# A change to a kernel

A Trainium2 kernel in Tile for eight cores. Each change is traced through the code before it is run; then its result is given, and at the end why.

## The inputs

From the reference program:

~~~python
kernel_name = 'mk_decoder_postln_d1_seqx_r4_5d1401'
~~~

The reference program's inputs, by name, type and shape, before any split over the cores:

~~~text
x: bfloat16 [32, 112, 256]
ctx_1024: bfloat16 [32, 375, 256]
L0_attn_Wq: bfloat16 [256, 256]
L0_attn_bq: bfloat16 [256]
L0_attn_Wk: bfloat16 [256, 256]
L0_attn_bk: bfloat16 [256]
L0_attn_Wv: bfloat16 [256, 256]
L0_attn_bv: bfloat16 [256]
L0_attn_Wo: bfloat16 [256, 256]
L0_attn_bo: bfloat16 [256]
L0_xattn_in_proj_weight: bfloat16 [768, 256]
L0_xattn_in_proj_bias: bfloat16 [768]
L0_xattn_out_proj_weight: bfloat16 [256, 256]
L0_xattn_out_proj_bias: bfloat16 [256]
L0_xattn_lambda_q1: bfloat16 [8]
L0_xattn_lambda_k1: bfloat16 [8]
L0_xattn_lambda_q2: bfloat16 [8]
L0_xattn_lambda_k2: bfloat16 [8]
L0_ffn_gate_w: bfloat16 [8, 256]
L0_ffn_w1: bfloat16 [8, 1024, 256]
L0_ffn_w2: bfloat16 [8, 256, 1024]
L0_ffn_w3: bfloat16 [8, 1024, 256]
~~~

## The kernel

This version passes the check below.

~~~python
import numpy as np
import concourse.bass as bass
import concourse.tile as tile
from concourse import mybir
from concourse.dve_ops import TENSOR_MUL_SAT
BF = mybir.dt.bfloat16
F32 = mybir.dt.float32
ALU = mybir.AluOpType
ACT = mybir.ActivationFunctionType
AX = mybir.AxisListType
NB, T, D, S = 4, 112, 256, 375
NT = NB * T
NS = NB * S
E, F = 8, 1024
EPS = 1e-5
def input_shard_spec():
    m = ("core_a", "core_b", "hbm")
    return {"x": (m, None, None), "ctx_1024": (m, None, None)}
def _const_table():
    t = np.zeros((128, 4 + 2 + 128 + 128), np.float32)
    r = np.arange(128)
    for j in range(4):
        t[:, j] = (r % 32) // 8 == j
    for j in range(2):
        t[:, 4 + j] = (r % 32) // 16 == j
    t[:, 6:134] = np.eye(128)
    t[:, 134:] = np.triu(np.ones((128, 128)), 1)
    return t
def kernel(tc, ins, outs):
    nc = tc.nc
    x, ctx = ins["x"], ins["ctx_1024"]
    out = outs[0]
    V, A, G, PE = nc.vector, nc.scalar, nc.gpsimd, nc.tensor
    with (
        tc.sbuf_pool(name="per", bufs=1) as sp,
        tc.sbuf_pool(name="wk", bufs=2) as wk,
    ):
        at_cm = tc.sbuf_pool(name="at", bufs=1)
        at = at_cm.__enter__()
        def tload(name, src, cols):
            t = at.tile([128, 2, cols], BF, name=name)
            nc.sync.dma_start_transpose(out=t[:], in_=src)
            return t
        xflat = x[:, :, :].flatten_outer_dims()
        cflat = ctx[:, :, :].flatten_outer_dims()
        xT = tload("xT", xflat, NT)
        WqT = tload("WqT", ins["L0_attn_Wq"][:, :], 256)
        WkT = tload("WkT", ins["L0_attn_Wk"][:, :], 256)
        WvT = tload("WvT", ins["L0_attn_Wv"][:, :], 256)
        ipT = tload("ipT", ins["L0_xattn_in_proj_weight"][:, :], 768)
        ctxT = at.tile([128, 2, 1504], BF, name="ctxT")
        nc.sync.dma_start_transpose(out=ctxT[:, :, 0:1488], in_=cflat[0:1488, :])
        WoT = tload("WoT", ins["L0_attn_Wo"][:, :], 256)
        ctail = tload("ctail", cflat[1484:1500, :], 16)
        opT = tload("opT", ins["L0_xattn_out_proj_weight"][:, :], 256)
        def expert(pool, e):
            ts = [pool.tile([128, *sh], BF, name=f"{n}T{e}") for n, sh in (("w1", (2, F)), ("w3", (2, F)), ("w2", (8, D)))]
            for t, n in zip(ts, ("w1", "w3", "w2")):
                nc.sync.dma_start_transpose(out=t[:], in_=ins["L0_ffn_" + n][e, :, :])
            return ts
        wT = [expert(sp, e) for e in range(E - 1)]
        table = nc.inline_tensor(_const_table())
        bcol = sp.tile([128, 4, 2], BF, name="bcol")
        ipb = ins["L0_xattn_in_proj_bias"]
        nc.scalar.dma_start(out=bcol[:, 0], in_=ins["L0_attn_bq"][:].rearrange("(g p) -> p g", p=128))
        nc.scalar.dma_start(out=bcol[:, 1], in_=ins["L0_attn_bk"][:].rearrange("(g p) -> p g", p=128))
        xn = at.tile([T, NB, D], BF, name="xn")
        nc.scalar.dma_start(out=xn[:], in_=x[:, :, :].rearrange("b t d -> t b d"))
        nc.scalar.dma_start(out=bcol[:, 2:4], in_=ipb[0:512].rearrange("(j g p) -> p j g", p=128, j=2))
        brow = sp.tile([128, 4, D], BF, name="brow")
        cmask = sp.tile([128, 6], F32, name="cmask")
        nc.gpsimd.dma_start(out=cmask[:], in_=table[:, 0:6])
        nc.gpsimd.dma_start(out=brow[:, 0], in_=ins["L0_attn_bv"][:].partition_broadcast(128))
        nc.gpsimd.dma_start(out=brow[:, 2], in_=ins["L0_attn_bo"][:].partition_broadcast(128))
        ident = sp.tile([128, 128], BF, name="ident")
        nc.gpsimd.dma_start(out=ident[:], in_=table[:, 6:134])
        nc.gpsimd.dma_start(out=brow[:, 1], in_=ipb[512:768].partition_broadcast(128))
        nc.gpsimd.dma_start(out=brow[:, 3], in_=ins["L0_xattn_out_proj_bias"][:].partition_broadcast(128))
        def fill(ap, v, eng=G):
            eng.memset(ap, v)
        bcf = sp.tile([128, 4, 2], F32, name="bcf")
        V.tensor_copy(bcf[:, 0:2], bcol[:, 0:2])
        V.tensor_copy(bcf[:, 2:4], bcol[:, 2:4])
        bkm = sp.tile([128, 2], F32, name="bkm")
        V.tensor_scalar(out=bkm[:], in0=cmask[:, 4:6], scalar1=bcf[:, 1, 1:2], scalar2=None, op0=ALU.mult)
        Vs = at.tile([T, NB, 16, 17], BF, name="Vs")
        Vc = at.tile([128, NB * 3, 16, 17], BF, name="Vc")
        NE = 6
        ebuf = [at.tile([128, 2 * 448 + 16], BF, name=f"eb{i}") for i in range(NE + 4)]
        qT = at.tile([128, 2, NT + 16], BF, name="qT")
        Kbd = at.tile([128, 2, 2, NT], BF, name="Kbd")
        KcT = at.tile([128, 2, 1504], BF, name="KcT")
        Qbd = at.tile([128, 2, 4, NT], BF, name="Qbd")
        xres = at.tile([T, NB, D], BF, name="xres")
        x1b = at.tile([T, NB, D], BF, name="x1b")
        x1r = at.tile([T, NB, D], BF, name="x1r")
        x1T = at.tile([128, 2, NT], BF, name="x1T")
        x2b = sp.tile([128, NB, D], BF, name="x2b")
        sid = sp.tile([128, NB, E], F32, name="sid")
        x2T = sp.tile([128, 2, NT], BF, name="x2T")
        gT = sp.tile([128, 2, E], BF, name="gT")
        rall = sp.tile([T, NB, 48], F32, name="rall")
        mhalf = sp.tile([T, 1], F32, name="mhalf")
        fill(mhalf[:], -0.5)
        one = sp.tile([T, 1], F32, name="one")
        fill(one[:], 1.0)
        eps = sp.tile([T, 1], F32, name="eps")
        fill(eps[:], EPS)
        fill(qT[:, :, NT:], 0.0)
        for i in range(NE + 4):
            fill(ebuf[i][:, 896:], 0.0)
        fill(Vs[:, :, :, 16:17], 1.0)
        fill(Vc[:, :, :, 16:17], 1.0)
        fill(KcT[:, :, 1500:], 0.0)
        fill(ctxT[:, :, 1500:], 0.0)
        fill(x2b[96:], 0.0)
        fill(sid[96:], 0.0)
        ones = sp.tile([T, 128], BF, name="ones")
        fill(ones[:], 1.0)
        iota = sp.tile([128, 2 * NT], mybir.dt.float16, name="iota")
        G.iota(iota[:], pattern=[[1, 2 * NT]], base=1, channel_multiplier=0, allow_small_or_imprecise_dtypes=True)
        for b in range(NB):
            G.tensor_tensor(out=xres[:, b], in0=xn[:, b], in1=brow[:T, 2], op=ALU.add)
        ectr = [0]
        def next_e():
            t = ebuf[ectr[0] % NE]
            ectr[0] += 1
            return t
        def ln_stats(r):
            st = wk.tile([T, 6], F32, name="st", bufs=4)
            mv = wk.tile([T, 2], F32, name="mv", bufs=4)
            rs = wk.tile([T, 1], F32, name="rs", bufs=4)
            V.bn_stats(out=st[:], in_=r)
            V.bn_aggr(out=mv[:], in_=st[:])
            V.tensor_scalar(out=mv[:, 1:2], in0=mv[:, 1:2], scalar1=EPS, scalar2=None, op0=ALU.add)
            G.tensor_tensor(out=rs[:], in0=mv[:, 1:2], in1=mhalf[:], op=ALU.pow)
            return mv, rs
        def ln(r, ob):
            ln_apply(r, ob, *ln_stats(r))
        def ln_apply(r, ob, mv, rs):
            V.tensor_scalar(out=ob, in0=r, scalar1=mv[:, 0:1], scalar2=rs[:, 0:1], op0=ALU.subtract, op1=ALU.mult)
        with tc.psum_pool(name="ps", bufs=1) as pp:
            edge = [0]
            def ms(shape, dt=F32):
                if edge[0]:
                    return wide(shape, dt)
                return pp.tile(shape, dt, name="x", bufs=2)
            def wide(shape, dt=F32):
                return pp.tile(shape, dt, name="sc", bufs=3)
            def sc():
                return pp.tile([128, 2, 512], F32, name="sc", bufs=3)
            def transpose_tokens(src, dst, al=None):
                pt = (al or ms)([128, 2, T], BF)
                for k in range(2):
                    PE.transpose(pt[:, k, :], src[:, k * 128:(k + 1) * 128], ident[:T, :T])
                V.tensor_copy(dst, pt[:])
            def warm(n):
                p = sc()
                for _ in range(n):
                    PE.matmul(p[:, 0, 0:448], wz[:, 0:128], wz[:], start=True, stop=True)
            wz = at.tile([128, 448], BF, name="wz")
            V.memset(wz[:], 0.0)
            warm(10)
            pq = sc()
            for g in range(2):
                for k in range(2):
                    PE.matmul(pq[:, g, 0:NT], WqT[:, k, g * 128:(g + 1) * 128], xT[:, k, :], start=k == 0, stop=k == 1)
            for g in range(2):
                A.activation(qT[:, g, 0:NT], pq[:, g, 0:NT], ACT.Identity, bias=bcf[:, 0, g:g + 1])
            pk = sc()
            for g in range(2):
                for k in range(2):
                    PE.matmul(pk[:, g, 0:NT], WkT[:, k, g * 128:(g + 1) * 128], xT[:, k, :], start=k == 0, stop=k == 1)
            V.scalar_tensor_tensor(
                out=Kbd[:, 0], in0=pk[:, 0, 0:NT].unsqueeze(1).broadcast_to([128, 2, NT]), scalar=bcf[:, 1, 0:1],
                in1=cmask[:, 4:6].unsqueeze(2).broadcast_to([128, 2, NT]), op0=ALU.add, op1=ALU.mult,
            )
            for i in range(2):
                A.activation(Kbd[:, 1, i], pk[:, 1, 0:NT], ACT.Identity, bias=bkm[:, i:i + 1], scale=cmask[:, 4 + i:5 + i])
            def self_scores(b):
                es = []
                for g in range(2):
                    for h2 in range(2):
                        if (g * 2 + h2) % 2 == 0:
                            e = ebuf[(b * 2 if b < 2 else NE + (b - 2) * 2) + g]
                        p = sc()
                        for q in range(2):
                            rows = slice(64 * h2 + 32 * q, 64 * h2 + 32 * q + 32)
                            PE.matmul(p[:, q, 0:224], qT[rows, g, b * T:b * T + 128], Kbd[rows, g, :, b * T:(b + 1) * T], start=True, stop=True)
                        A.activation(e[:T, h2 * 448:(h2 + 1) * 448].rearrange("p (q n) -> p q n", q=2), p[:T, :, 0:224], ACT.Exp, scale=1.0 / 16)
                    es.append(e)
                return es
            def out_proj(o, w, res, al=None, held=False):
                al = al or ms
                oT = wk.tile([128, 2, T], BF, name="oT", bufs=4)
                transpose_tokens(o, oT[:], al)
                yield 1
                p = al([T, D])
                for k in range(2):
                    PE.matmul(p[:], oT[:, k, :], w[:, k, :], start=k == 0, stop=k == 1 and not held)
                if held:
                    PE.matmul(p[:], ident[:T, :T], res, start=False, stop=True)
                    return p
                r = wk.tile([T, D], F32, name="r", bufs=4)
                V.tensor_tensor(out=r[:], in0=p[:], in1=res, op=ALU.add)
                return r
            def self_av(b, es):
                o = at.tile([T, D], BF, name=f"os{b}")
                av = pp.tile([128, 16, 17], F32, name="x", bufs=2)
                first = True
                for g in range(2):
                    for blk in range(4):
                        for j in range(2):
                            h = g * 8 + blk * 2 + j
                            off = blk * 224 + j * 112
                            PE.matmul(av[:, h], es[g][:T, off:off + 128], Vs[:, b, h, :], start=first, stop=True, skip_group_check=True)
                            first = False
                V.reciprocal(rall[:, b, 32:48], av[:T, :, 16])
                V.tensor_tensor(
                    out=o[:].rearrange("p (h d) -> p h d", d=16), in0=av[:T, :, 0:16],
                    in1=rall[:, b, 32:48].unsqueeze(2).broadcast_to([T, 16, 16]), op=ALU.mult,
                )
                return o
            def self_out(b, o, al=None):
                r = yield from out_proj(o[:], WoT, xres[:, b], al)
                mv, rs = ln_stats(r[:])
                yield -3
                ln_apply(r[:], x1b[:, b], mv, rs)
                yield 1
                transpose_tokens(x1b[:, b], x1T[:, :, b * T:(b + 1) * T], al)
                G.tensor_tensor(out=x1r[:, b], in0=x1b[:, b], in1=brow[:T, 3], op=ALU.add)
                yield 1
                p = (al or ms)([128, 2, T])
                for g in range(2):
                    for k in range(2):
                        PE.matmul(p[:, g], ipT[:, k, g * 128:(g + 1) * 128], x1T[:, k, b * T:(b + 1) * T], start=k == 0, stop=k == 1)
                for g in range(2):
                    V.scalar_tensor_tensor(
                        out=Qbd[:, g, :, b * T:(b + 1) * T],
                        in0=p[:, g].unsqueeze(1).broadcast_to([128, 4, T]), scalar=bcf[:, 2, g:g + 1],
                        in1=cmask[:, 0:4].unsqueeze(2).broadcast_to([128, 4, T]), op0=ALU.add, op1=ALU.mult,
                    )
                yield 1
            def self_v(b2):
                p = sc()
                for i in range(2):
                    b = b2 * 2 + i
                    for k in range(2):
                        PE.matmul(p[:T, i, 0:D], xT[:, k, b * T:(b + 1) * T], WvT[:, k, :], start=k == 0, stop=k == 1)
                for i in range(2):
                    V.tensor_tensor(
                        out=Vs[:, b2 * 2 + i, :, 0:16], in0=p[:T, i, 0:D].rearrange("p (h d) -> p h d", d=16),
                        in1=brow[:T, 0].rearrange("p (h d) -> p h d", d=16), op=ALU.add,
                    )
            def ctx_keys(j):
                p = sc()
                for g in range(2):
                    for k in range(2):
                        PE.matmul(p[:, g, 0:500], ipT[:, k, 256 + g * 128:256 + (g + 1) * 128], ctxT[:, k, j * 500:(j + 1) * 500], start=k == 0, stop=k == 1)
                for g in range(2):
                    A.activation(KcT[:, g, j * 500:(j + 1) * 500], p[:, g, 0:500], ACT.Identity, bias=bcf[:, 3, g:g + 1])
            def ctx_values(u):
                p = sc()
                for i in range(2):
                    for k in range(2):
                        PE.matmul(p[:, i, 0:D], ctxT[:, k, (u + i) * 125:(u + i) * 125 + 128], ipT[:, k, 512:768], start=k == 0, stop=k == 1)
                V.tensor_tensor(
                    out=Vc[:, u:u + 2, :, 0:16], in0=p[:, :, 0:D].rearrange("p i (h d) -> p i h d", d=16),
                    in1=brow[:, 1].rearrange("p (h d) -> p h d", d=16).unsqueeze(1).broadcast_to([128, 2, 16, 16]), op=ALU.add,
                )
            def run(gen):
                for _ in gen:
                    pass
            def keys_late(j, g):
                p = ms([128, 500])
                for k in range(2):
                    PE.matmul(p[:], ipT[:, k, 256 + g * 128:256 + (g + 1) * 128], ctxT[:, k, j * 500:(j + 1) * 500], start=k == 0, stop=k == 1)
                V.tensor_scalar(out=KcT[:, g, j * 500:(j + 1) * 500], in0=p[:], scalar1=bcf[:, 3, g:g + 1], scalar2=None, op0=ALU.add)
            def values_late(u):
                p = ms([128, D])
                for k in range(2):
                    PE.matmul(p[:], ctxT[:, k, u * 125:u * 125 + 128], ipT[:, k, 512:768], start=k == 0, stop=k == 1)
                V.tensor_tensor(
                    out=Vc[:, u, :, 0:16], in0=p[:].rearrange("p (h d) -> p h d", d=16),
                    in1=brow[:, 1].rearrange("p (h d) -> p h d", d=16), op=ALU.add,
                )
            es = [self_scores(0)]
            self_v(0)
            os_ = [self_av(0, es[0])]
            run(self_out(0, os_[0]))
            es += [self_scores(1)]
            V.tensor_copy(ctxT[:, :, 1488:1500], ctail[:, :, 4:16])
            ctx_keys(0)
            es += [self_scores(2)]
            ctx_values(0)
            ctx_keys(1)
            os_ += [self_av(1, es[1])]
            es += [self_scores(3)]
            ctx_values(2)
            ctx_values(4)
            self_v(1)
            gn = sp.tile([E, D], BF, name="gn")
            nc.gpsimd.dma_start(out=gn[:], in_=ins["L0_ffn_gate_w"][:, :])
            lamv = sp.tile([128, 4, 8], BF, name="lamv")
            for i, n in enumerate(("q1", "k1", "q2", "k2")):
                nc.gpsimd.dma_start(out=lamv[:, i], in_=ins["L0_xattn_lambda_" + n][:].partition_broadcast(128))
            tri = sp.tile([128, 128], BF, name="tri")
            nc.gpsimd.dma_start(out=tri[:], in_=table[:, 134:])
            lp = sp.tile([128, 2, 8], F32, name="lp")
            ls = sp.tile([128, 2], F32, name="ls")
            cf = sp.tile([128, 2], F32, name="cf")
            lv = lamv[:].rearrange("p (a b) c -> p a b c", b=2)
            V.tensor_tensor(out=lp[:], in0=lv[:, :, 0], in1=lv[:, :, 1], op=ALU.mult)
            V.tensor_reduce(out=ls[:], in_=lp[:], axis=AX.X, op=ALU.add)
            A.activation(ls[:], ls[:], ACT.Exp)
            G.memset(cf[:, 0:1], 0.8)
            V.scalar_tensor_tensor(out=cf[:, 1:2], in0=ls[:, 1:2], scalar=-0.2, in1=ls[:, 0:1], op0=ALU.add, op1=ALU.subtract)
            V.tensor_scalar(out=cf[:, 1:2], in0=cf[:, 1:2], scalar1=0.8, scalar2=None, op0=ALU.mult)
            pg = ms([128, 2, E], BF)
            for k in range(2):
                PE.transpose(pg[:, k, :], gn[:, k * 128:(k + 1) * 128], ident[:E, :E])
            V.tensor_copy(gT[:], pg[:])
            M = sp.tile([T, NB, E], BF, name="M")
            R = route_tiles(sp)
            Pe = sp.tile([128, E, 2, NT], BF, name="P")
            Pl = {0: wk.tile([128, 2, NT], BF, name="Pl")}
            def P(e, b):
                return Pe[:, e, b] if b < 2 else Pl[e][:, b - 2]
            dummy = sp.tile([T, 1], F32, name="dummy")
            io8 = sp.tile([T, 2, E], mybir.dt.uint32, name="io8")
            G.iota(io8[:], pattern=[[0, 2], [1, E]], base=0, channel_multiplier=0)
            def scores(b, g, c, h2):
                p = sc()
                for q in range(2):
                    blk = h2 * 2 + q
                    rows = slice(32 * blk, 32 * blk + 32)
                    PE.matmul(p[:, q, 0:448], KcT[rows, g, b * S + c * 125:b * S + c * 125 + 128], Qbd[rows, g, :, b * T:(b + 1) * T], start=True, stop=True)
                return p
            def exps(p):
                e = next_e()
                A.activation(e[:125, 0:896].rearrange("p (q n) -> p q n", q=2), p[:125, :, 0:448], ACT.Exp, scale=8.0 ** -0.5)
                return e
            avs, ob = {}, {}
            def values(e, b, g, c, h2):
                if c == 0 and h2 == 0:
                    avs[b, g] = pp.tile([128, 16, 17], F32, name="x", bufs=2)
                av = avs[b, g]
                for q in range(2):
                    for j in range(4):
                        h = (h2 * 2 + q) * 2 + j // 2
                        off = q * 448 + j * 112
                        PE.matmul(av[:, h * 2 + j % 2], e[:125, off:off + 128], Vc[:125, b * 3 + c, g * 8 + h, :], start=c == 0 and h2 == 0 and q == 0 and j == 0, stop=c == 2, skip_group_check=True)
                if c == 2 and h2 == 1:
                    norm(b, g, av)
            def norm(b, g, av):
                if g == 0:
                    ob[b] = wk.tile([T, D], BF, name="o")
                rr = rall[:, b, g * 16:(g + 1) * 16]
                rc = wk.tile([T, 8, 2], F32, name="rc")
                t = wk.tile([T, 16, 17], F32, name="t")
                V.tensor_copy(t[:], av[:T])
                V.reciprocal(rr, t[:, :, 16])
                V.tensor_tensor(out=rc[:], in0=rr.rearrange("p (h s) -> p h s", s=2), in1=cf[:T].unsqueeze(1).broadcast_to([T, 8, 2]), op=ALU.mult)
                t0 = t[:, :, 0:16]
                V.tensor_tensor(out=t0, in0=t0, in1=rc[:].rearrange("p h s -> p (h s)").unsqueeze(2).broadcast_to([T, 16, 16]), op=ALU.mult)
                t2 = t0.rearrange("p (h s) d -> p h s d", s=2)
                V.tensor_tensor(out=ob[b][:, g * 128:(g + 1) * 128].rearrange("p (h d) -> p h d", d=16), in0=t2[:, :, 1], in1=t2[:, :, 0], op=ALU.add)
            def cross_out(b, al=None):
                al = al or ms
                last = b == NB - 1
                yield 0 if last else 3
                r = yield from out_proj(ob[b][:], opT, x1r[:, b], al, last)
                mv, rs = ln_stats(r[:])
                yield -3
                ln_apply(r[:], x2b[:T, b], mv, rs)
                yield 1
                transpose_tokens(x2b[:T, b], x2T[:, :, b * T:(b + 1) * T], al)
                yield 1
                gs = al([T, E])
                for k in range(2):
                    PE.matmul(gs[:], x2T[:, k, b * T:(b + 1) * T], gT[:, k, :], start=k == 0, stop=k == 1)
                route_top(nc, R, b, gs, io8, M[:, b])
                yield 2
                rk = al([T, E])
                PE.matmul(rk[:], tri[:T, :T], M[:, b], start=True, stop=b == 0)
                for bb in range(b):
                    PE.matmul(rk[:], ones[:, :T], M[:, bb], start=False, stop=bb == b - 1)
                if last:
                    counts(al)
                V.scalar_tensor_tensor(out=sid[:T, b], in0=rk[:], scalar=1.0, in1=M[:, b], op0=ALU.add, op1=ALU.mult)
                yield 0
                if last:
                    V.tensor_scalar(out=cnt[:], in0=cp[0][:], scalar1=1.0, scalar2=None, op0=ALU.max)
                    for bb in (2, 3):
                        select(V, 0, bb)
                    V.tensor_copy(pf[0][:, 1:], cp[0][:])
                V.tensor_scalar(out=R["rk"][:, b], in0=rk[:], scalar1=1.0, scalar2=None, op0=ALU.add)
                if b < 2:
                    for e in range(E):
                        if e % 2 == 0:
                            yield -1
                        select(V, e, b)
            def select(eng, e, b):
                eng.tensor_scalar(out=P(e, b), in0=iota[:, 0:NT], scalar1=sid[:, b, e:e + 1], scalar2=None, op0=ALU.is_equal)
            cnt = sp.tile([128, E], mybir.dt.int32, name="cnt")
            pf = [sp.tile([128, E + 1], F32, name=f"pf{i}") for i in range(4)]
            for t in pf:
                G.memset(t[:, 0:1], 0.0)
            cp = []
            def counts(al):
                cp.append(al([128, E]))
                for b in range(NB):
                    PE.matmul(cp[0][:], ones[:], M[:, b], start=b == 0, stop=b == NB - 1)
            units = [(b, g, c, h2) for b in range(NB) for g in range(2) for c in range(3) for h2 in range(2)]
            n = len(units)
            chains = []
            eng = mybir.EngineType
            with tc.manual_schedule(engines={eng.PE, eng.Activation, eng.DVE, eng.Pool}):
                es_, done = [], 0
                now = [0]
                def tick():
                    now[0] += 1
                    busy = False
                    for ch in list(chains):
                        if ch[1] <= now[0] and (ch[2] or not busy):
                            busy = busy or not ch[2]
                            lag = next(ch[0], None)
                            if lag is None:
                                chains.remove(ch)
                            else:
                                ch[1:] = [now[0] + abs(lag), lag < 0]
                def start(gen):
                    chains.append([gen, now[0], False])
                def av_upto(last):
                    nonlocal done
                    while done <= last and done < n:
                        u = units[done]
                        values(es_[done], *u)
                        done += 1
                        if done % 12 == 0 and done < n:
                            start(cross_out(u[0]))
                def queries(b):
                    o = self_av(b, es[b])
                    yield 2
                    yield from self_out(b, o)
                def context():
                    for g in range(2):
                        keys_late(2, g)
                        yield 1
                    for u in range(6, 12):
                        values_late(u)
                        yield 1
                start(self_out(1, os_[1]))
                start(queries(2))
                start(context())
                start(queries(3))
                for p in range(0, n, 2):
                    ps = [scores(*units[p]), scores(*units[p + 1])]
                    tick()
                    edge[0] = 0
                    es_ += [exps(q) for q in ps]
                    av_upto(p - 2)
                    edge[0] = done > 0 and done % 6 == 0
                    tick()
                edge[0] = 0
                A.activation(dummy[:], mhalf[:], ACT.Silu)
                av_upto(n)
                last = cross_out(NB - 1, wide)
                while True:
                    more = next(last, None) is not None
                    for ch in list(chains):
                        if next(ch[0], None) is None:
                            chains.remove(ch)
                    if not more and not chains:
                        break
        at_cm.__exit__(None, None, None)
        late_cm = tc.sbuf_pool(name="late", bufs=1)
        late = late_cm.__enter__()
        mine = late.tile([T, NB, D], BF, name="mine")
        with tc.psum_pool(name="ps2", bufs=1) as pp:
            def sh(eng, i, dims):
                r = eng.shape_register(i)
                eng.move_shape([r], [dims])
                return r
            pr, ar, vr = {}, {}, {}
            def regs(e):
                for eng, d in ((V, vr), (PE, pr), (A, ar)):
                    d[e] = sh(eng, e, [(1, eng.value_load(cnt[0:1, e:e + 1]))])
            yc = late.tile([128, 2, 3 * NT], BF, name="yc")
            yt = [late.tile([128, 2, 512], BF, name=f"yt{i}") for i in range(2)]
            PwT = late.tile([128, 7, NT + 16], BF, name="PwT")
            wT.append(expert(late, E - 1))
            every = late.tile([T, NB, 8, D], BF, name="every")
            Pw = late.tile([T, NB, 2, 2 * NT], BF, name="Pw")
            ysm = late.tile([128, 7, D], BF, name="ysm")
            off = sp.tile([128, E + 1], mybir.dt.int32, name="off")
            slot = sp.tile([T, NB, 2], F32, name="slot")
            cs = sp.tile([T, NB, E], F32, name="cs")
            z8 = sp.tile([T, NB, 2, E], F32, name="z8")
            xs = {}
            def dispatch(e, k):
                if k == 0:
                    xs[e] = late.tile([128, 2, 512], BF, name="xs", bufs=2)
                xg = pp.tile([128, 512], F32, name="xg", bufs=1)
                for b in range(NB):
                    PE.matmul(xg[:, 0:NT].shape_from_register(pr[e]), x2b[:, b, k * 128:(k + 1) * 128], P(e, b).shape_from_register(pr[e]), start=b == 0, stop=b == NB - 1)
                if k == 0 or e > 0:
                    A.activation(xs[e][:, k, 0:NT].shape_from_register(ar[e]), xg[:, 0:NT].shape_from_register(ar[e]), ACT.Copy)
                else:
                    V.tensor_copy(xs[e][:, k, 0:NT].shape_from_register(vr[e]), xg[:, 0:NT].shape_from_register(vr[e]))
            def prefix():
                for i, d in enumerate((1, 2, 4)):
                    G.tensor_copy(pf[i + 1][:, 0:d], pf[i][:, 0:d])
                    G.tensor_tensor(out=pf[i + 1][:, d:], in0=pf[i][:, d:], in1=pf[i][:, :E + 1 - d], op=ALU.add)
                G.tensor_copy(off[:], pf[3][:])
                G.tensor_tensor(out=cs[:], in0=R["rk"][:], in1=pf[3][:T, 0:E].unsqueeze(1).broadcast_to([T, NB, E]), op=ALU.add)
                G.tensor_tensor(out=z8[:], in0=R["oh"][:], in1=cs[:].unsqueeze(2).broadcast_to([T, NB, 2, E]), op=ALU.mult)
            def weights(b, i):
                V.tensor_scalar(out=Pw[:, b, i], in0=iota[:T, :], scalar1=slot[:, b, i:i + 1], scalar2=R["rz"][:, b, i:i + 1], op0=ALU.is_equal, op1=ALU.mult)
                if i == 1:
                    G.tensor_tensor(out=Pw[:, b, 0], in0=Pw[:, b, 0], in1=Pw[:, b, 1], op=ALU.add)
            def weights_t(w):
                pt = pp.tile([128, NT], BF, name="xg", bufs=1)
                for b in range(NB):
                    PE.transpose(pt[:, b * T:(b + 1) * T], Pw[:, b, 0, w * 128:(w + 1) * 128], ident[:T, :T])
                A.activation(PwT[:, w, 0:NT], pt[:], ACT.Copy)
            def second(e, f, h, y):
                for d in range(2):
                    PE.matmul(y[d][:].shape_from_register(pr[e]), wT[e][2][:, f, d * 128:(d + 1) * 128], h[:].shape_from_register(pr[e]), start=f == 0, stop=f == 7)
                if f == 7:
                    t = yt[e % 2]
                    A.activation(t[:, 0, 0:NT].shape_from_register(ar[e]), y[0][:].shape_from_register(ar[e]), ACT.Copy)
                    if e == E - 1:
                        V.tensor_copy(t[:, 1, 0:NT].shape_from_register(vr[e]), y[1][:].shape_from_register(vr[e]))
                    else:
                        A.activation(t[:, 1, 0:NT].shape_from_register(ar[e]), y[1][:].shape_from_register(ar[e]), ACT.Copy)
                    o = G.value_load(off[0:1, e:e + 1], min_val=0, max_val=2 * NT)
                    G.tensor_copy(yc[:, :, bass.ds(o, NT)], t[:, :, 0:NT])
            windows = {(4, 6): 0, (5, 0): 1, (5, 6): 2, (6, 0): 3, (6, 6): 4, (7, 0): 5, (7, 3): 6}
            eng = mybir.EngineType
            with tc.manual_schedule(engines={eng.PE, eng.Activation, eng.DVE, eng.Pool}):
                regs(0)
                dispatch(0, 0)
                dispatch(0, 1)
                prefix()
                for t in yt:
                    G.memset(t[:], 0.0)
                G.memset(PwT[:, :, NT:], 0.0)
                rw = route_weights(nc, R)
                regs(1)
                pend, step, hold = [], 0, 0
                for e in range(E):
                    y = [pp.tile([128, NT], F32, name=f"y{d}", bufs=1) for d in range(2)]
                    for f in range(8):
                        step += 1
                        fs = slice(f * 128, (f + 1) * 128)
                        h1 = pp.tile([128, NT], F32, name="h1", bufs=2)
                        h3 = pp.tile([128, NT], F32, name="h3", bufs=3)
                        for hh, w in ((h1, wT[e][0]), (h3, wT[e][1])):
                            for k in range(2):
                                PE.matmul(hh[:].shape_from_register(pr[e]), w[:, k, fs], xs[e][:, k, 0:NT].shape_from_register(pr[e]), start=k == 0, stop=k == 1)
                        s = late.tile([128, NT], BF, name="s", bufs=3)
                        A.activation(s[:].shape_from_register(ar[e]), h1[:].shape_from_register(ar[e]), ACT.Silu)
                        h = late.tile([128, NT], BF, name="h", bufs=7)
                        V.custom_op(TENSOR_MUL_SAT, out=h[:].shape_from_register(vr[e]), in0=s[:].shape_from_register(vr[e]), in1=h3[:].shape_from_register(vr[e]), s0=3.3e38, s1=-3.3e38)
                        pend.append((e, f, h, y))
                        for _ in range(2):
                            if len(pend) > 3 and (pend[0][1] > 0 or step >= hold):
                                if pend[0][1] == 7:
                                    hold = step + 2
                                second(*pend.pop(0))
                        if e + 1 < E:
                            if f == 0:
                                Pl[e + 1] = wk.tile([128, 2, NT], BF, name="Pl")
                                for b in (2, 3):
                                    V.tensor_scalar(out=P(e + 1, b).shape_from_register(vr[e + 1]), in0=iota[:, 0:NT].shape_from_register(vr[e + 1]), scalar1=sid[:, b, e + 1:e + 2], scalar2=None, op0=ALU.is_equal)
                            if f in (2, 4):
                                dispatch(e + 1, f // 2 - 1)
                        if e == 0:
                            next(rw, None)
                        if f == 5 and e + 2 < E:
                            regs(e + 2)
                        if (e, f) == (0, 5):
                            V.tensor_reduce(out=slot[:], in_=z8[:], axis=AX.X, op=ALU.add)
                        if f == 6 and e < NB:
                            weights(e, 0)
                        if f == 1 and 0 < e <= NB:
                            weights(e - 1, 1)
                        if (e, f) in windows:
                            weights_t(windows[e, f])
                for q in pend:
                    second(*q)
                for i in range(5):
                    warm = pp.tile([128, NT], F32, name="xg", bufs=1)
                    PE.matmul(warm[:], ident[:], PwT[:, i, 0:NT], start=True, stop=True)
                for w in range(7):
                    pt = pp.tile([128, D], BF, name=("h1", "h3")[w % 2], bufs=2 + w % 2)
                    for d in range(2):
                        PE.transpose(pt[:, d * 128:(d + 1) * 128], yc[:, d, w * 128:(w + 1) * 128], ident[:])
                    (V.tensor_copy if w % 2 else A.copy)(ysm[:, w], pt[:])
                A.activation(dummy[:], mhalf[:], ACT.Sqrt, bias=one[:])
                ps = {}
                for b in range(NB):
                    p = ps[b] = pp.tile([128, D], F32, name=("h1", "h3")[b % 2], bufs=2 + b % 2)
                    for w in range(7):
                        PE.matmul(p[:], PwT[:, w, b * T:b * T + 128], ysm[:, w], start=w == 0, stop=False)
                    PE.matmul(p[:T], ident[:T, :T], x2b[:T, b], start=False, stop=True)
                st = [wk.tile([T, 6], F32, name=f"fs{b}") for b in range(NB)]
                mv = [wk.tile([T, 2], F32, name=f"fm{b}") for b in range(NB)]
                sd = [wk.tile([T, 1], F32, name=f"fd{b}") for b in range(NB)]
                def stats(b):
                    V.bn_stats(out=st[b][:], in_=ps[b][:T])
                    V.bn_aggr(out=mv[b][:], in_=st[b][:])
                    A.activation(sd[b][:], mv[b][:, 1:2], ACT.Sqrt, bias=eps[:])
                def final(b):
                    V.reciprocal(sd[b][:], sd[b][:])
                    ln_apply(ps[b][:T], mine[:, b], mv[b], sd[b])
                stats(0)
                for b in range(NB):
                    if b + 1 < NB:
                        stats(b + 1)
                    final(b)
            with tc.collective(replica_groups=[list(range(8))], shared_outs=[every[:, b] for b in range(NB)], sems=NB) as cc:
                for b in range(NB):
                    cc.remote_dma_broadcast_einops(every[:, b], mine[:, b], remote_sem=cc.sems[b], repeat="R p f -> S p R f")
                for b in range(NB):
                    cc.wait_inc(cc.sems[b], 16, acquire=[every[:, b]])
                    (nc.sync if b % 2 == 0 else nc.scalar).dma_start(out=out[:, :, :].rearrange("(r b) t d -> b t r d", r=8)[b], in_=every[:, b])
        late_cm.__exit__(None, None, None)
def route_tiles(sp):
    t = lambda n, *sh: sp.tile([T, NB, *sh], F32, name=f"r{n}")
    r = dict(s=t("s", E), ng=t("ng", E), m=t("m", 8), oh=t("oh", 2, E), fac=t("fac", 2, E), d=t("d", 2, E),
             keep=t("keep", 2, E), ex=t("ex", 2, E), z=t("z", 2), rz=t("rz", 2), rk=t("rk", E))
    r["ix"] = sp.tile([T, NB, 8], mybir.dt.uint32, name="rix")
    return r
def route_top(nc, r, b, gs, io8, M):
    V = nc.vector
    oh = r["oh"][:, b]
    V.max(out=r["m"][:, b], in_=gs[:])
    V.max_index(out=r["ix"][:, b], in_max=r["m"][:, b], in_values=gs[:])
    V.tensor_tensor(out=oh, in0=io8[:], in1=r["ix"][:, b, 0:2].unsqueeze(2).broadcast_to([T, 2, E]), op=ALU.is_equal)
    V.tensor_tensor(out=M, in0=oh[:, 0], in1=oh[:, 1], op=ALU.add)
    V.tensor_copy(r["s"][:, b], gs[:])
def route_weights(nc, r):
    V, A = nc.vector, nc.scalar
    s, d, fac, keep, ex, oh = r["s"], r["d"], r["fac"], r["keep"], r["ex"], r["oh"]
    mb = r["m"][:, :, 0:2].unsqueeze(3).broadcast_to([T, NB, 2, E])
    V.scalar_tensor_tensor(out=r["ng"][:], in0=s[:], scalar=-1.0, in1=s[:], op0=ALU.mult, op1=ALU.max)
    V.tensor_tensor(out=d[:], in0=mb, in1=s[:].unsqueeze(2).broadcast_to([T, NB, 2, E]), op=ALU.subtract)
    V.tensor_tensor(out=fac[:], in0=mb, in1=r["ng"][:].unsqueeze(2).broadcast_to([T, NB, 2, E]), op=ALU.max)
    yield
    V.scalar_tensor_tensor(out=keep[:], in0=fac[:], scalar=0.02, in1=d[:], op0=ALU.mult, op1=ALU.is_ge)
    V.tensor_scalar(out=d[:], in0=d[:], scalar1=0.0, scalar2=None, op0=ALU.max)
    V.tensor_tensor(out=keep[:, :, 1], in0=keep[:, :, 1], in1=oh[:, :, 0], op=ALU.subtract)
    yield
    A.activation(ex[:], d[:], ACT.Tanh, scale=0.5)
    yield
    V.tensor_scalar(out=d[:], in0=ex[:], scalar1=1.0, scalar2=None, op0=ALU.add)
    V.tensor_scalar(out=ex[:], in0=ex[:], scalar1=-1.0, scalar2=1.0, op0=ALU.mult, op1=ALU.add)
    V.reciprocal(d[:], d[:])
    V.tensor_tensor(out=ex[:], in0=ex[:], in1=keep[:], op=ALU.mult)
    yield
    V.tensor_tensor(out=ex[:], in0=ex[:], in1=d[:], op=ALU.mult)
    V.tensor_reduce(out=r["z"][:], in_=ex[:], axis=AX.X, op=ALU.add)
    yield
    V.reciprocal(r["rz"][:], r["z"][:])
~~~

## The check

Each version is built for the chip and then run in the instruction-level simulator with its race detector on. The run must end, and the outputs must be finite and agree with the reference within bounds. A version can fail by a data race, a semaphore race, a deadlock, NaN or inf, wrong values, a read of memory that it has not written, or a refusal by the build. The simulator fills memory that was never written with NaN and refuses most reads of bytes that still belong to an earlier tile. Tile gives a tile its slot at its first write; tiles of one tag take their slots in the order in which the code first writes them, while other ready work may be reordered; a deadlock over slots is found when the kernel is built. The race detector takes semaphore waits and drains, with what follows from them, as order. Queue order serves between TensorE's matmuls and transposes, except in the row-tile case below; on another engine it does not order a compute instruction's write after an earlier compute instruction's read, whatever the distance. It also counts as data races, when nothing orders them, two engines on one PSUM bank and 32-partition quadrant, reads included; two matmuls from different row tiles of one tiling mode into one bank and quadrant; and two Pool instructions in which different Q7 cores both read or both write the same 16 partitions, the cores being counted from each operand's start partition. A wait on an engine's compute instruction covers its earlier compute instructions. Most reads of SBUF or PSUM bytes last written under another tensor's name are refused, padding included.

## Change 1, to the kernel above

~~~diff
--- before.py
+++ after.py
@@ -88,7 +88,7 @@
         NE = 6
         ebuf = [at.tile([128, 2 * 448 + 16], BF, name=f"eb{i}") for i in range(NE + 4)]
         qT = at.tile([128, 2, NT + 16], BF, name="qT")
-        Kbd = at.tile([128, 2, 2, NT], BF, name="Kbd")
+        Kbd = [at.tile([128, 2, NT], BF, name=f"Kbd{g}") for g in range(2)]
         KcT = at.tile([128, 2, 1504], BF, name="KcT")
         Qbd = at.tile([128, 2, 4, NT], BF, name="Qbd")
         xres = at.tile([T, NB, D], BF, name="xres")
@@ -160,23 +160,24 @@
                     PE.matmul(p[:, 0, 0:448], wz[:, 0:128], wz[:], start=True, stop=True)
             wz = at.tile([128, 448], BF, name="wz")
             V.memset(wz[:], 0.0)
-            warm(10)
+            warm(8)
             pq = sc()
             for g in range(2):
                 for k in range(2):
                     PE.matmul(pq[:, g, 0:NT], WqT[:, k, g * 128:(g + 1) * 128], xT[:, k, :], start=k == 0, stop=k == 1)
             for g in range(2):
                 A.activation(qT[:, g, 0:NT], pq[:, g, 0:NT], ACT.Identity, bias=bcf[:, 0, g:g + 1])
-            pk = sc()
+            pk = [ms([128, NT]) for _ in range(2)]
             for g in range(2):
                 for k in range(2):
-                    PE.matmul(pk[:, g, 0:NT], WkT[:, k, g * 128:(g + 1) * 128], xT[:, k, :], start=k == 0, stop=k == 1)
+                    PE.matmul(pk[g][:], WkT[:, k, g * 128:(g + 1) * 128], xT[:, k, :], start=k == 0, stop=k == 1)
             V.scalar_tensor_tensor(
-                out=Kbd[:, 0], in0=pk[:, 0, 0:NT].unsqueeze(1).broadcast_to([128, 2, NT]), scalar=bcf[:, 1, 0:1],
+                out=Kbd[0][:], in0=pk[0][:].unsqueeze(1).broadcast_to([128, 2, NT]), scalar=bcf[:, 1, 0:1],
                 in1=cmask[:, 4:6].unsqueeze(2).broadcast_to([128, 2, NT]), op0=ALU.add, op1=ALU.mult,
             )
             for i in range(2):
-                A.activation(Kbd[:, 1, i], pk[:, 1, 0:NT], ACT.Identity, bias=bkm[:, i:i + 1], scale=cmask[:, 4 + i:5 + i])
+                A.activation(Kbd[1][:, i], pk[1][:], ACT.Identity, bias=bkm[:, i:i + 1], scale=cmask[:, 4 + i:5 + i])
+            warm(6)
             def self_scores(b):
                 es = []
                 for g in range(2):
@@ -186,7 +187,7 @@
                         p = sc()
                         for q in range(2):
                             rows = slice(64 * h2 + 32 * q, 64 * h2 + 32 * q + 32)
-                            PE.matmul(p[:, q, 0:224], qT[rows, g, b * T:b * T + 128], Kbd[rows, g, :, b * T:(b + 1) * T], start=True, stop=True)
+                            PE.matmul(p[:, q, 0:224], qT[rows, g, b * T:b * T + 128], Kbd[g][rows, :, b * T:(b + 1) * T], start=True, stop=True)
                         A.activation(e[:T, h2 * 448:(h2 + 1) * 448].rearrange("p (q n) -> p q n", q=2), p[:T, :, 0:224], ACT.Exp, scale=1.0 / 16)
                     es.append(e)
                 return es
@@ -194,7 +195,7 @@
                 al = al or ms
                 oT = wk.tile([128, 2, T], BF, name="oT", bufs=4)
                 transpose_tokens(o, oT[:], al)
-                yield 1
+                yield 2
                 p = al([T, D])
                 for k in range(2):
                     PE.matmul(p[:], oT[:, k, :], w[:, k, :], start=k == 0, stop=k == 1 and not held)
@@ -226,10 +227,10 @@
                 mv, rs = ln_stats(r[:])
                 yield -3
                 ln_apply(r[:], x1b[:, b], mv, rs)
-                yield 1
+                yield 2
                 transpose_tokens(x1b[:, b], x1T[:, :, b * T:(b + 1) * T], al)
                 G.tensor_tensor(out=x1r[:, b], in0=x1b[:, b], in1=brow[:T, 3], op=ALU.add)
-                yield 1
+                yield 2
                 p = (al or ms)([128, 2, T])
                 for g in range(2):
                     for k in range(2):
@@ -240,7 +241,7 @@
                         in0=p[:, g].unsqueeze(1).broadcast_to([128, 4, T]), scalar=bcf[:, 2, g:g + 1],
                         in1=cmask[:, 0:4].unsqueeze(2).broadcast_to([128, 4, T]), op0=ALU.add, op1=ALU.mult,
                     )
-                yield 1
+                yield 2
             def self_v(b2):
                 p = sc()
                 for i in range(2):
@@ -289,16 +290,12 @@
             os_ = [self_av(0, es[0])]
             run(self_out(0, os_[0]))
             es += [self_scores(1)]
-            V.tensor_copy(ctxT[:, :, 1488:1500], ctail[:, :, 4:16])
             ctx_keys(0)
             es += [self_scores(2)]
             ctx_values(0)
             ctx_keys(1)
             os_ += [self_av(1, es[1])]
             es += [self_scores(3)]
-            ctx_values(2)
-            ctx_values(4)
-            self_v(1)
             gn = sp.tile([E, D], BF, name="gn")
             nc.gpsimd.dma_start(out=gn[:], in_=ins["L0_ffn_gate_w"][:, :])
             lamv = sp.tile([128, 4, 8], BF, name="lamv")
@@ -373,9 +370,9 @@
                 mv, rs = ln_stats(r[:])
                 yield -3
                 ln_apply(r[:], x2b[:T, b], mv, rs)
-                yield 1
+                yield 2
                 transpose_tokens(x2b[:T, b], x2T[:, :, b * T:(b + 1) * T], al)
-                yield 1
+                yield 2
                 gs = al([T, E])
                 for k in range(2):
                     PE.matmul(gs[:], x2T[:, k, b * T:(b + 1) * T], gT[:, k, :], start=k == 0, stop=k == 1)
@@ -440,19 +437,24 @@
                         if done % 12 == 0 and done < n:
                             start(cross_out(u[0]))
                 def queries(b):
+                    if b == 2:
+                        self_v(1)
+                        yield 2
                     o = self_av(b, es[b])
                     yield 2
                     yield from self_out(b, o)
                 def context():
-                    for g in range(2):
-                        keys_late(2, g)
-                        yield 1
-                    for u in range(6, 12):
+                    for u in range(2, 12):
+                        if u == 6:
+                            for g in range(2):
+                                keys_late(2, g)
+                                yield 2
                         values_late(u)
-                        yield 1
+                        yield 2
+                V.tensor_copy(ctxT[:, :, 1488:1500], ctail[:, :, 4:16])
+                start(context())
                 start(self_out(1, os_[1]))
                 start(queries(2))
-                start(context())
                 start(queries(3))
                 for p in range(0, n, 2):
                     ps = [scores(*units[p]), scores(*units[p + 1])]
~~~

### Trace

1. The hunks, in order.
 - `Kbd` becomes two tiles `Kbd0`, `Kbd1` of `[128, 2, NT]` BF, the same bytes in total.
 - `warm(10)` becomes `warm(8)`. `pk` moves from one `sc` tile to two `ms` tiles (tag `x`). The `Kbd` writes and the `self_scores` read are re-indexed, and `warm(6)` follows the last `Kbd` write.
 - `out_proj`: `yield 1` becomes `yield 2`. `self_out`: three `yield 1` become `yield 2`.
 - The straight-line part loses the `ctail` copy, `ctx_values(2)`, `ctx_values(4)` and `self_v(1)`.
 - `cross_out`: two `yield 1` become `yield 2`.
 - `queries(2)` first runs `self_v(1)` and yields 2. `context` covers u = 2 to 11 with `keys_late` at u = 6, all with lag 2. The `ctail` copy precedes the chains, and `context` is started first instead of third.

2. `Kbd` split. `Kbd[0][:]` is `[128, 2, 448]`, written by the `scalar_tensor_tensor`. `Kbd[1][:, i]` is `[128, 448]`, written for i = 0 and 1 by ACT. The read `Kbd[g][rows, :, b * T:(b + 1) * T]` is `[32, 2, 112]`, 224 columns, matching `p[:, q, 0:224]`. Both tiles are fully written before `self_scores(0)`. Closed.

3. `pk` in tag `x`. Each tile is 448 fp32 = 1792 bytes, within one 2 KiB bank. The tags total 2 + 3·2 = 8 banks, unchanged. Two `x` tiles are live, one read by DVE and one by ACT, in different banks, so the PSUM page's collision rule is not touched. Both are released before the first later `x` tile (`self_av(0)`) needs a slot, and nothing between them needs one. For `sc`, the order is warm, pq, warm, and nothing stays held. The extra `warm(6)` reads `wz`, which a memset wrote. Closed.

4. `ctail` copy moved. It writes `ctxT` columns 1488 to 1499. Reads issued before it are `ctx_keys(0)` and `ctx_keys(1)`, columns 0 to 999, and `ctx_values(0)`, columns 0 to 252. None reaches 1488. Later readers are `keys_late` (1000 to 1499) and `values_late(11)` (1375 to 1502, whose last columns are zero-filled). Closed by the column ranges.

5. The chains now carry data that was ready before, so the schedule decides what is written. `tick()` raises `now`, then visits the chains in list order and runs one if `ch[1] <= now[0] and (ch[2] or not busy)`. An ordinary step sets `busy`, so there is one ordinary step per tick. A step that yielded a negative lag resumes regardless of `busy`. Loop trip i (p = 2i) issues its scores after exactly 2i ticks, then makes two ticks. `edge` stays 0: `av_upto(p - 2)` leaves `done` = p − 1, which is odd, so `done % 6 == 0` never holds with `done > 0`.
 Needs in program order:
 - `scores` for b = 1 starts at i = 6 (after tick 12), b = 2 at i = 12 (after tick 24), b = 3 at i = 18 (after tick 36). Each reads `Qbd[..., b * T:(b + 1) * T]`.
 - `values` for unit 4 (b = 0, c = 2) runs at i = 3, after tick 7, and reads `Vc[:, 2]`.

6. `context` is first in the list with lag 2, so it runs on ticks 1, 3, 5 and so on: u = 2, 3, 4, 5 on ticks 1, 3, 5, 7; keys g = 0, 1 on 9, 11; u = 6 to 11 on 13, 15, 17, 19, 21, 23; its end on 25.
 Is `Vc[:, 2]` late? It is issued on tick 1 and needed after tick 7. `Vc[:, 6]` is issued on tick 13 and needed at i = 13, after tick 27. `KcT` columns 1000 to 1002 are first read at i = 13 (b = 2, c = 1: 875 to 1002), after tick 26; they are issued on tick 9. Closed for `Vc` and `KcT`.

7. Odd ticks are now always busy, so the other ordinary steps share the even ticks. Name the steps of `self_out`: S1 transpose of `o` (lag 2), S2 projection and statistics (lag −3), S3 `ln_apply` (lag 2), S4 transpose into `x1T` (lag 2), S5 `Qbd` write (lag 2), S6 end.
 - tick 2: `self_out(1)` S1, ready at 4.
 - tick 4: S2, ready at 7 with priority.
 - tick 6: `queries(2)` runs `self_v(1)`, ready at 8.
 - tick 7: `context`, then S3 of `self_out(1)`, ready at 9.
 - tick 8: `queries(2)` runs `self_av(2)`, ready at 10. Its `Vs[:, 2]` came on tick 6.
 - tick 10: `self_out(1)` S4, ready at 12. `queries(2)` is blocked by `busy`.
 - tick 12: `self_out(1)` S5 writes `Qbd` for b = 1, ready at 14.
 Trip 6 issues its b = 1 scores right after tick 12. This closes with no tick to spare.

8. Does b = 2 meet its deadline, tick 24?
 - tick 14: `self_out(1)` S6 ends; even the ending sets `busy`, so `queries(2)` waits again.
 - tick 15: `context`. Afterwards trip 7 finishes unit 11 and starts `cross_out(0)` at the end of the list.
 - tick 16: `queries(2)` S1, ready at 18.
 - tick 18: S2, ready at 21 with priority.
 - tick 20: `queries(3)` runs `self_av(3)`, ready at 22.
 - tick 21: `context`, then S3 of `queries(2)`, ready at 23.
 - tick 22: `queries(2)` is not ready; `queries(3)` S1 runs.
 - tick 23: `context` (u = 11) sets `busy`; `queries(2)` is blocked.
 - tick 24: `queries(2)` S4, ready at 26.
 Trip 12 then calls `scores(*units[24])`, with units[24] = (2, 0, 0, 0). S5, which holds the only `Qbd` write for b = 2, cannot be issued before tick 26.

9. Does anything else write `Qbd` columns 224 to 335? The `fill` calls cover `mhalf`, `one`, `eps`, `qT`, `ebuf`, `Vs`, `Vc`, `KcT`, `ctxT`, `x2b`, `sid`, `ones`, never `Qbd`. The only writer is the `scalar_tensor_tensor` in `self_out`, called for b = 0 (straight line), b = 1 (tick 12) and b = 2, 3 in the chains. The read `Qbd[rows, g, :, b * T:(b + 1) * T]` is therefore issued on bytes not yet written. Can the scheduler move the write earlier? The trip is inside `tc.manual_schedule`, and the dependency follows from trace order: a write traced after a read is ordered behind it. So this is no race; the matmul takes the unwritten NaN fill on every schedule.

10. Remaining places. `self_av(3)` on tick 20 reads `Vs[:, 3]`, written on tick 6: closed. Tag `x` has two buffers, one held by an open `av`. `cross_out` holds `rk` across `yield 0`, so a step of another chain taking a third `x` between could stall. `cross_out(0)` stands last in the list, but its rank step comes several steps after tick 25, when `context` has ended. That is only a possibility, and the finding of step 8 does not depend on it.

11. Ranking. The certain fault is the b = 2 scores reading `Qbd` columns that only a later S5 writes; the cause is `context` taking every odd tick together with the lags of 2. The tiles themselves have been written in part (b = 0, 1), so the build has no slot to complain of. Forecast: a read of never-written memory by the score matmul of unit 24. The NaN that follows would be a second sign of the same fault.

Verdict before the run: it reads memory that it has not written, or goes out of bounds (chance of passing: 4 in 100).

### Result

The version read memory that it had not written, or went out of bounds.

~~~text
concourse.bass_interp.WorkerFailure: Worker process crashed during simulation: 1 (exit code 1), 2 (exit code 1), 3 (exit code 1), 4 (exit code 1), 5 (exit code 1), 6 (exit code 1), 7 (exit code 1), 8 (exit code 1)
Worker 1 raised RuntimeError: Attempt to read data for sbuf tensor Qbd_200 (id: 59) accessed memory that's uninitialized
(The other workers' errors are in this exception's `raised`, and on stderr.)
~~~

## Trying a fix

Step 8 found this fault. The message's uninitialized `Qbd_200` is the tile `Qbd`, whose b = 2 columns are read after tick 24 but written on tick 26 at the earliest. Starting `context` first set this off. A repair must let `self_out(1)` and `queries(2)` outrank it, while it still meets the `Vc` deadlines.

~~~diff
--- before.py
+++ after.py
@@ -453,7 +453,7 @@
                         yield 2
                 V.tensor_copy(ctxT[:, :, 1488:1500], ctail[:, :, 4:16])
-                start(context())
                 start(self_out(1, os_[1]))
                 start(queries(2))
+                start(context())
                 start(queries(3))
                 for p in range(0, n, 2):
~~~

Recounted, `Qbd` is written on ticks 10, 16 and 32, against deadlines 12, 24 and 36. `Vc[:, 2]` comes on tick 5, needed after 7; late keys come on 15 and 17, needed after 26. The tightest slot is tag `o`: `cross_out(0)` reads `ob[0]` on tick 33, just before `ob[2]` is written. No other chain takes an `x` tile while `rk` is held. A miscount or a fault hidden so far remains the risk. Chance of passing: 87 in 100.

The patched version passed the check.

The run confirms that the reordering suffices: the read is accepted and the build finds no slot deadlock, as forecast for tags `o` and `x`. The tick counts rest on recounting, and the patched version was not run on a chip. The patch cures the fault by tracing the b = 2 write before its reader, so that the read waits for it. The word "must" before the patch was too strict: any change that traces this write by tick 24 removes this fault. It gives up only the first place of `context`; the lags of 2 and the moved work stay.

## Why change 1 failed

The rule is the check's: a matmul such as these scores may not read bytes never written. Under `tc.manual_schedule`, a write traced after its reader cannot supply it. In the original kernel `queries(2)` stood ahead of the shorter `context`, and the lags that the change raised to 2 were 1. A chip would be harmed too: by the code, those scores would use bytes that no query was written to (not run).

The trace in hindsight. The forecast was right, and by the real cause. Step 8 decided it: its ticks recount correctly.

Step 9 has one false statement, "the matmul takes the unwritten NaN fill on every schedule": the simulator refused the read with a RuntimeError, so no NaN was carried on; step 11's "NaN that follows" falls with it.

Step 10 left a stall over tag `x` open, with `rk` held across `yield 0`. Slot deadlocks are found while building and this version reached simulation, so that doubt is settled. The patched version keeps those `cross_out` lines and passed.

To carry over. When a change alters lags or the order of chains under a hand-written `tick()`, count the ticks to each chain's write and compare them with the trip whose code reads it, since a read traced first gets no wait for the later write.
